# A change to a kernel

A Trainium2 kernel in raw Bass. Each change is traced through the code before it is run; then its result is given, and at the end why.

## The inputs

From the reference program:

~~~python
kernel_name = 'mk_adaln_ffn_d2_seqx_r8_0a114b'
~~~

The reference program's inputs, by name, type and shape:

~~~text
x: float32 [32, 32, 256]
cond_2048: float32 [32, 256]
L0_cond_b: float32 [256]
L0_ffn_attn_norm_w: float32 [256]
L0_ffn_q_w: float32 [2048, 256]
L0_ffn_k_w: float32 [512, 256]
L0_ffn_v_w: float32 [512, 256]
L0_ffn_o_w: float32 [256, 2048]
L0_ffn_q_norm_w: float32 [128]
L0_ffn_k_norm_w: float32 [128]
L0_ffn_ffn_norm_w: float32 [256]
L0_ffn_gate_w: float32 [8, 256]
L0_ffn_wg: float32 [8, 176, 256]
L0_ffn_wu: float32 [8, 176, 256]
L0_ffn_wd: float32 [8, 256, 176]
L1_cond_ada_w: float32 [256, 1536]
L1_cond_ada_b: float32 [1536]
L1_cond_qkv_w: float32 [256, 6144]
L1_cond_qkv_b: float32 [6144]
L1_cond_out_w: float32 [2048, 256]
L1_cond_out_b: float32 [256]
L1_cond_ffn_w1: float32 [256, 1024]
L1_cond_ffn_b1: float32 [1024]
L1_cond_ffn_w2: float32 [1024, 256]
L1_cond_ffn_b2: float32 [256]
L1_ffn_A: float32 [8, 64, 256]
L1_ffn_B: float32 [8, 256, 64]
L1_ffn_Wr: float32 [8, 256]
L1_ffn_br: float32 [8]
~~~

## The kernel

This version passes the check below. Parts that the changes do not touch are left out, as marked.

~~~python
from contextlib import ExitStack
import numpy as np
import concourse.bass as bass
from concourse import mybir
ALU = mybir.AluOpType
ACT = mybir.ActivationFunctionType
F32 = mybir.dt.float32
U32 = mybir.dt.uint32
F32R = mybir.dt.float32r
AX_X = mybir.AxisListType.X
P = 128
D = 256
DH = 128
DK = D // P
BATCH, SEQ = 32, 32
TOK = BATCH * SEQ
TILES = TOK // P
BT = P // SEQ
HQ, HKV = 16, 4
REP = HQ // HKV
BANK = 512
CHUNKS = TOK // BANK
CB = BANK // SEQ
CT = BANK // P
# ... lines 25 to 28 left out
MI = EI // P
GROUPS = HQ // 4
MLP = 4 * D
MM = MLP // P
RANK = 64
ER = NE * RANK
MR = ER // P
NADA = 6 * DK
# ... lines 37 to 41 left out
SS = 3
# ... lines 43 to 55 left out
def build_program(nc, x_tok, x_T, cond_T, cols, consts, rope_w, w_qkv0, w_o0, w_gate0, w_moe, w_ada,
                  w_attn1, w_ffn1, w_lora, w_r, out):
    with ExitStack() as ctx:
        def sb(name, shape, dt=F32):
            return ctx.enter_context(nc.sbuf_tensor(name, shape, dt))
        def sem(name):
            return ctx.enter_context(nc.semaphore(name))
# ... lines 63 to 68 left out
        ada = sb("ada", [P, NADA, BATCH])
        xT = sb("xT", [P, DK, TOK])
        yT = sb("yT", [P, DK, TOK])
# ... lines 72 to 78 left out
        strm_hi = sb("strm_hi", [P, SS, 4, P], F32R)
        strm_lo = sb("strm_lo", [P, SS, 4, P], F32R)
        raw_s = sb("raw_s", [P, SS * STREAM])
        work = sb("work", [P, 9728])
        bd = sb("bd", [P, 2, 16, BT, SEQ])
        pT = sb("pT", [P, HQ, SEQ])
        sm_s = sb("sm_s", [P, 16, SEQ])
        sm_e = sb("sm_e", [P, 16, SEQ])
# ... lines 87 to 100 left out
        ps = ctx.enter_context(nc.psum_tensor("ps", [P, 8, BANK], F32))
        comb_dram = nc.dram_tensor("comb_dram", [2, NE, TOK], F32, kind="Internal").ap()
        def c_(name, k=0, n=1):
            return col[:, COLS[name][0] + k:COLS[name][0] + k + n]
# ... lines 105 to 115 left out
        def carve(sizes):
            at, found = 0, []
# ... lines 118 to 124 left out
        PAIR = 2
# ... lines 126 to 143 left out
        qT1, kT1 = carve([4 * BANK, 4 * BANK])
        v1_ = work[:, 8 * BANK:16 * BANK]
        v1 = v1_.rearrange("p (r t n) -> p r t n", r=2, t=CT)
# ... lines 147 to 162 left out
        def flat(ap):
            return ap.rearrange("p a b -> p (a b)")
        def f32(ap):
            return ap.bitcast(F32)
        def batches(ap, n):
            return ap.rearrange("p (b l) -> p b l", b=n)
        def over(ap, n):
            return ap.unsqueeze(len(ap.shape)).broadcast_to([*ap.shape, n])
# ... lines 171 to 190 left out
        s_out1 = sem("out1")
# ... lines 192 to 202 left out
        s_piece_hi = sem("piece_hi")
        s_slice_hi = sem("slice_hi")
        s_squares = sem("squares")
        s_yrstd = sem("yrstd")
        s_s0_taken = sem("s0_taken")
# ... lines 208 to 214 stand in the diff
        s_ln2st = sem("ln2st")
        s_l2rstd = sem("l2rstd")
        s_xturn = sem("xturn")
        s_toep = sem("toep")
        s_y_act = sem("y_act")
# ... lines 220 to 242 left out
        s_xT1_copied = sem("xT1_copied")
        s_s1 = sem("s1")
        s_q1_copied = sem("q1_copied")
        s_pv1 = sem("pv1")
        s_pv1_hi = sem("pv1_hi")
        s_s1_shifted = sem("s1_shifted")
# ... lines 249 to 269 left out
        s_ada_ready = sem("ada_ready")
# ... lines 271 to 277 left out
        s_x1_ready = sem("x1_ready")
        s_z_ready = sem("z_ready")
        s_xn1_ready = sem("xn1_ready")
        s_pv1_lo = sem("pv1_lo")
# ... lines 282 to 286 left out
        s_bd1 = sem("bd1")
# ... lines 288 to 294 left out
        QK = NPROJ - 1
        ORDER = (QK - 1, *range(QK - 1), QK)
        QK_BANK = (2, 3, 0, 1, 2)
        Y_FIRST, Y_REST = slice(0, 2), slice(2, TILES)
        U = GROUPS * CHUNKS
# ... lines 300 to 303 left out
        HD = DH // 2
# ... lines 305 to 311 left out
        def parts_of(n, f):
# ... lines 313 to 315 left out
            return strm_hi[:, f % SS], strm_lo[:, f % SS]
        def conv_out(q, b, tiles):
            c, s = divmod(q, PAIR)
            rows = slice(SEQ * b, SEQ * (b + 1))
            src = ps[SEQ * q:SEQ * (q + 1), 4:8, :].rearrange("p e (i t b) -> p e i t b", i=SEQ // 2, b=BT)
            dst = hid[rows].rearrange("p t (e s i c) -> p s c e i t", e=4, s=PAIR, c=2)
            return dst[:, s, c, :, :, tiles], src[:, :, :, tiles, b]
# ... lines 323 to 328 stand in the diff
            return (s_out1, 4 * (u + 1)) if s == 3 else (s_proj1, 12 * u + 4 * (s + 1))
        @block.sync
        def _(sp):
            sp.dma_start(col[:], cols).then_inc(ld_cols, 16)
            sp.dma_start(cst[:], consts).then_inc(ld_consts, 16)
            sp.dma_start(xT[:], x_T).then_inc(ld_x, 16)
# ... lines 335 to 353 left out
            def spread(dst, layer, m, width, done_sem, s=slice(0, TOK)):
                lo, at = m * P, 0
                parts = []
                while at < P:
# ... lines 358 to 361 left out
                if len(parts) == 1:
                    e, at, n = parts[0]
                    parts = [(e, 0, n // 2), (e, n // 2, n - n // 2)]
                for e, at, n in parts:
                    sp.dma_start(dst[at:at + n, :], comb_dram[layer, e:e + 1, s].broadcast_to([n, s.stop - s.start])).then_inc(done_sem, 16)
# ... lines 367 to 388 left out
            for f in range(SS, MM + MR - 1):
                sp.wait_ge(s_slice_lo, MI + f - SS + 1)
                src = w_ffn1[f] if f < MM else w_lora[f - MM]
                sp.dma_start(raw_t[:, f % SS, 0:2 * D], src).then_inc(ld_slice[f % SS], 16)
# ... lines 393 to 405 left out
        def _(pool):
            G = nc.gpsimd
            done = [0]
            def link(ins):
                done[0] += 1
                ins.then_inc(s_pool_chain, 1)
                pool.wait_ge(s_pool_chain, done[0])
            def inv_root(dst, src, n, scale, eps, done_sem):
                link(G.tensor_scalar(dst, src, scale, eps, ALU.mult, ALU.add))
                G.tensor_tensor(dst, dst, half[:, 0:n], ALU.pow).then_inc(done_sem, 1)
            def piece_lo(i, raw, slot):
                pool.wait_ge(s_piece_hi, i + 1)
                G.tensor_tensor(flat(w_lo[:, slot]), raw, flat(f32(w_hi[:, slot])),
                                ALU.subtract).then_inc(s_piece_lo, 1)
            def slice_lo(n, f, parts, last=True):
                pool.wait_ge(s_slice_hi, n + 1)
                hi, lo = parts_of(n, f)
                ins = G.tensor_tensor(flat(lo[:, 0:parts, :]), raw_t[:, f % SS, 0:parts * P],
                                      flat(f32(hi[:, 0:parts, :])), ALU.subtract)
                if last:
                    ins.then_inc(s_slice_lo, 1)
            link(G.memset(half[:], -0.5))
            pool.wait_ge(s_toep, BT)
            for i in range(NPROJ):
                piece_lo(i, raw0(i), i)
            def stats0(t):
# ... lines 432 to 435 left out
                for a, n in ((0, HKV), (HKV, HQ)):
# ... lines 437 to 440 left out
                    dst = nrt[:, t % 2, a:a + n]
                    link(G.tensor_scalar(dst, ssq[:, t % 2, a:a + n], r, r, ALU.mult, ALU.mult))
                    link(G.tensor_scalar(dst, dst, 1.0 / DH, 1e-6, ALU.mult, ALU.add))
                    link(G.tensor_tensor(dst, dst, half[:, 0:n], ALU.pow))
                    G.tensor_scalar(nrm[:, t % 2, a:a + n], dst, r, 1.0 if a == 0 else DH ** -0.5,
# ... lines 446 to 454 stand in the diff
            def moe_slice_lo(f):
                slice_lo(f, f, 4, last=False)
                G.tensor_tensor(down_lo[:, f % SS, :], raw_t[:, f % SS, 2 * D:3 * D], f32(down_hi[:, f % SS, :]),
                                ALU.subtract).then_inc(s_slice_lo, 1)
            for f in range(SS):
# ... lines 460 to 464 left out
            def mod_lo(n, t, src, done_sem):
                pool.wait_ge(s_mod_hi, n + 1)
                G.tensor_tensor(act_lo[:, :, t * P:(t + 1) * P], src.rearrange("p (m n) -> p m n", m=DK),
                                f32(act_hi[:, :, t * P:(t + 1) * P]), ALU.subtract).then_inc(done_sem, 1)
            for c in range(CHUNKS):
                for t in range(c * CT, (c + 1) * CT + 2):
# ... lines 471 to 473 left out
                    if t >= c * CT + 2:
                        mod_lo(t - 2, t - 2, mt[:, t % 2, :], s_xn1_ready)
# ... lines 476 to 493 left out
            G.tensor_tensor(flat(strm_lo[:, MM % SS, 2:4, :]), raw_t[:, 0, 2 * D:3 * D],
                            flat(f32(strm_hi[:, MM % SS, 2:4, :])), ALU.subtract).then_inc(s_slice_lo, 1)
# ... lines 496 to 498 left out
        def _(act):
            A = nc.scalar.activation
            squares = [0]
            def square(src, n, total):
                if squares[0] >= 3:
                    act.wait_ge(s_squares, squares[0] - 2)
                A(junk[:, squares[0] % 3, 0:n], src, ACT.Square, accum_out=total).then_inc(s_squares, 1)
                squares[0] += 1
            def piece_hi(i, raw_slot, slot):
                act.wait_ge(ld_piece[raw_slot], 16 * ((i - NPROJ) // RAWS + 2))
                A(flat(w_hi[:, slot]), raw_p[:, raw_slot, :], ACT.Copy).then_inc(s_piece_hi, 1)
            def slice_hi(n, f, parts, last=True):
                uses = f // SS + 1 if n < MI else (MI - 1 - f % SS) // SS + 1 + f // SS + 1
                act.wait_ge(ld_slice[f % SS], 16 * uses)
                ins = A(flat(parts_of(n, f)[0][:, 0:parts, :]), raw_t[:, f % SS, 0:parts * P], ACT.Copy)
                if last:
                    ins.then_inc(s_slice_hi, 1)
            def moe_slice_hi(f):
                slice_hi(f, f, 4, last=False)
                A(down_hi[:, f % SS, :], raw_t[:, f % SS, 2 * D:3 * D], ACT.Copy).then_inc(s_slice_hi, 1)
# ... lines 519 to 522 left out
            act.dma_start(shifts[SEQ * (BT - 1):P, 0:run - SEQ], flat_w(BT - 1, run - SEQ)).then_inc(ld_shifts, 16)
            edge_w = bass.AP(tensor=cols.tensor, offset=cols.offset + (P - 1) * NCOLS + COLS["convw"][0] + SEQ,
                             ap=[[1, SEQ], [1, SEQ]])
            act.dma_start(shifts[SEQ * (BT - 1):P, run - SEQ:run], edge_w).then_inc(ld_shifts, 16)
            def piece0_hi(i):
                act.wait_ge(ld_piece[i] if i < RAWS else ld_late[i - RAWS], 16)
                A(flat(w_hi[:, i]), raw0(i), ACT.Copy).then_inc(s_piece_hi, 1)
            def take_conv(tiles):
                for q in range(PAIR):
                    for b in range(BT):
                        A(*conv_out(q, b, tiles), ACT.Copy).then_inc(s_y_act, 1)
            def take_y(t):
                act.wait_ge(s_ytok_T, t + 1)
                for m in range(DK):
                    A(act_hi[:, m, t * P:(t + 1) * P], ps[:, Y_BANK, m * P:(m + 1) * P], ACT.Copy,
                      scale=c_("anw", m)).then_inc(s_yhi, 1)
            def square_y(t):
                square(hid[:, t, :], D, stat[:, t:t + 1])
            def exp0(t):
                act.wait_ge(s_s0_shifted, t + 1)
                A(sm_e[:], sm_s[:], ACT.Exp).then_inc(s_e0, 1)
            def take_proj(t, k):
                n = NPROJ * t + k
                act.wait_ge(s_proj0, n + 1)
                src = ps[:, k % 4, :]
                if k == NPROJ - 1:
# ... lines 549 to 551 left out
                    A(v0[:, t % 2, :], src, ACT.Copy, scale=stat[:, 8 + t:9 + t]).then_inc(s_v0_ready, 1)
# ... lines 553 to 557 left out
                A(raw[:, k, :], src, ACT.Copy).then_inc(s_raw_ready, 1)
                if k == 0 and t >= 1:
                    exp0(t - 1)
                at = 4 * k
                for h in range(4):
                    square(src[:, h * DH:(h + 1) * DH], DH, ssq[:, t % 2, at + h:at + h + 1])
            def take_qkT(t):
                if t >= 1:
                    act.wait_ge(s_s0, t)
                for k in range(QK):
                    f = QK * t + k
                    act.wait_ge(s_qkT_in_psum, f + 1)
                    A(qkT[:, k * BANK:(k + 1) * BANK], ps[:, QK_BANK[k], :], ACT.Copy).then_inc(s_qkT_copied, 1)
# ... lines 571 to 574 left out
            def take_pv0(t):
                if t >= 1:
                    act.wait_ge(s_o0_head, HQ * t)
                for b in range(BT):
                    act.wait_ge(s_pv0, BT * t + b + 1)
# ... lines 580 to 611 left out
            A(rt[:, 2], rt[:, 1], ACT.Exp).then_inc(s_gexp, 1)
            moe_slice_hi(1)
            moe_slice_hi(2)
            def hidden_hi(n):
# ... lines 616 to 618 left out
                A(hid_hi[:, n % 2, :], hm[:, n % 3, :], ACT.Copy).then_inc(s_hm_hi, 1)
            def gate(n):
# ... lines 621 to 623 left out
                A(sg[:, n % 2, :], ps[:, 4 + 2 * (n % 2), :], ACT.Silu).then_inc(s_sg_ready, 1)
# ... lines 625 to 627 left out
            for c in range(CHUNKS):
                A(cmbT[0:NE, c * BANK:(c + 1) * BANK], ps[0:NE, 2 + c, :], ACT.Copy).then_inc(s_combT_ready, 1)
# ... lines 630 to 642 left out
            def take_x1(t):
                act.wait_ge(s_zT, t + 1)
                src = ps[:, 6 + t % 2, 0:D].rearrange("p (m n) -> p m n", m=DK)
                A(xT[:, :, t * P:(t + 1) * P], src, ACT.Copy).then_inc(s_xT1_copied, 1)
            def mod_hi(n, t, src):
                act.wait_ge(s_mod, n + 1)
                A(act_hi[:, :, t * P:(t + 1) * P], src.rearrange("p (m n) -> p m n", m=DK),
                  ACT.Copy).then_inc(s_mod_hi, 1)
            def take_proj1(u):
                j = u // CHUNKS
                for k in range(12):
# ... lines 654 to 660 left out
                    src = ps[:, n % 2, :]
                    if k < 8:
                        if k == 0 and u >= 1:
                            act.wait_ge(s_s1, u)
                        dst, b = (qT1, "bq") if k < 4 else (kT1, "bk")
                        h = k % 4
                        A(dst[:, h * BANK:(h + 1) * BANK], src, ACT.Identity,
# ... lines 668 to 685 stand in the diff
            for t in range(CT + 1):
                if t < CT:
                    take_x1(t)
                if t >= 1:
                    mod_hi(t - 1, t - 1, mt[:, (t - 1) % 2, :])
            for u in range(U + 1):
                if u < U:
# ... lines 693 to 695 left out
                if u < U:
                    act.wait_ge(s_s1_shifted, u + 1)
                    A(sm_e[:], sm_s[:], ACT.Exp, scale=DH ** -0.5).then_inc(s_e1, 1)
# ... lines 699 to 701 left out
                if u < U:
# ... lines 703 to 707 left out
                if u == U - 1:
                    act.wait_ge(s_proj1, 12 * (U - 2))
                    act.wait_ge(s_out1, 4 * (U - 2))
                    for f in range(4):
                        slice_hi(MI + f, f, 4)
            for t in range(CT):
                act.wait_ge(s_x2T, t + 1)
                A(x2s[:, t, :], ps[:, 2 + t % 2, 0:D], ACT.Copy).then_inc(s_x2s_copied, 1)
            act.wait_ge(s_out1, 4 * U)
# ... lines 717 to 720 left out
            for t in range(CT, TILES):
                act.wait_ge(s_x2T, t + 1)
                A(x2s[:, t, :], ps[:, 2 + t % 2, 0:D], ACT.Copy).then_inc(s_x2s_copied, 1)
            for n, (m, c) in enumerate(FFN):
# ... lines 725 to 730 left out
                A(g32[:, n % 2, :], ps[:, 4 + n % 4, :], ACT.Gelu, bias=c_("b1", m)).then_inc(s_gelu, 1)
# ... lines 732 to 734 left out
                A(w_hi2[:, n % 4, :], g32[:, n % 2, :], ACT.Copy).then_inc(s_ghi, 1)
                if n in (4, 6):
                    slice_hi(MI + n // 2 + 4, n // 2 + 4, 4)
                if n == 8:
                    slice_hi(MI + MM, MM, 2)
                    act.wait_ge(ld_tail, 32)
                    A(flat(strm_hi[:, MM % SS, 2:4, :]), raw_t[:, 0, 2 * D:3 * D], ACT.Copy).then_inc(s_slice_hi, 1)
                if n in (10, 12):
                    slice_hi(MI + MM + n // 2 - 4, MM + n // 2 - 4, 2)
            def x4_hi(c):
                s = slice(c * BANK, (c + 1) * BANK)
                for m in range(DK):
                    act.wait_ge(s_x4_ready, DK * c + m + 1)
                    A(act_hi[:, m, s], xT[:, m, s], ACT.Copy).then_inc(s_x4_hi, 1)
            def router_exp(c):
                act.wait_ge(s_rsh, c + 1)
                A(rt[:, 2, c * CT:(c + 1) * CT], rt[:, 1, c * CT:(c + 1) * CT], ACT.Exp).then_inc(s_rexp, 1)
            def take_ups(first, end):
                for n in range(first, end):
                    act.wait_ge(s_lora_up, n + 1)
                    A(h1[:, n, :], ps[:, 4 + n % 4, :], ACT.Copy).then_inc(s_up_copied, 1)
            def take_selT(c):
                act.wait_ge(s_selT_psum, CT * (c + 1))
                A(selT[0:NE, c * BANK:(c + 1) * BANK], ps[0:NE, c, :], ACT.Copy).then_inc(s_selT_ready, 1)
# ... lines 759 to 768 left out
        def _(dve):
            done = [0]
            V = nc.vector
            def link(ins):
                done[0] += 1
                ins.then_inc(s_dve_chain, 1)
                dve.wait_ge(s_dve_chain, done[0])
# ... lines 776 to 782 left out
            for m in range(DK):
                for c in range(CHUNKS):
                    s = slice(c * BANK, (c + 1) * BANK)
                    V.transpose(yT[:, m, s], xT[:, m, s]).then_inc(s_xturn, 1)
            dve.wait_ge(ld_shifts, 16 * (BT + 1))
            every = "p i m l -> p (i m) l"
            for r in range(4):
                i = slice(r * SEQ // 4, (r + 1) * SEQ // 4)
                n = DK * SEQ // 4
                src = shifts.rearrange("p (i m l) -> p i m l", i=SEQ, m=DK)[:, i].rearrange(every)[:, :, ::-1]
                dst = toep[:, i].rearrange("p i m s l -> p (i m) s l")
# ... lines 794 to 799 left out
            def y_lo(t):
                dve.wait_ge(s_yhi, DK * (t + 1))
                s = slice(t * P, (t + 1) * P)
                for m in range(DK):
                    V.scalar_tensor_tensor(act_lo[:, m, s], ps[:, Y_BANK, m * P:(m + 1) * P], c_("anw", m),
                                           f32(act_hi[:, m, s]), ALU.mult, ALU.subtract).then_inc(s_ylo, 1)
# ... lines 806 to 816 left out
            def rope(t):
                for k in range(QK):
                    m = QK * t + k
                    at = (k + 1) % QK
                    dve.wait_ge(s_raw_ready, QK * t + at + 1)
                    src = raw[:, at, :]
# ... lines 823 to 825 left out
                    if k == QK - 1:
                        dve.wait_ge(s_nrm_ready, 2 * t + 1)
                        link(V.tensor_tensor(kn.rearrange("p (h d) -> p h d", h=4), src.rearrange("p (h d) -> p h d", h=4),
                                             over(nrm[:, t % 2, 0:HKV], DH), ALU.mult))
                        src = kn
                        i = 2
                    s4 = src.rearrange("p (h d) -> p h d", h=4)
# ... lines 833 to 835 left out
                    V.tensor_tensor(q4, s4, rep(tables[:, i, :], 4), ALU.mult)
                    link(V.tensor_tensor(r4.rearrange(halves, x=2), s4.rearrange(halves, x=2)[:, :, ::-1, :],
                                         rep(tables[:, i + 1, :], 4).rearrange(halves, x=2), ALU.mult))
                    V.tensor_tensor(q4, q4, r4, ALU.add).then_inc(s_roped, 1)
                    dve.wait_ge(s_roped, m + 1)
            def softmax_ratio(e_sem, e_count):
                dve.wait_ge(e_sem, e_count)
                link(V.tensor_reduce(sm_d[:], sm_e[:], AX_X, ALU.add))
                link(V.reciprocal(sm_r[:], sm_d[:]))
                link(V.tensor_tensor(sm_e[:], sm_e[:], over(sm_r[:], SEQ), ALU.mult))
            def softmax0_tail(t):
                softmax_ratio(s_e0, t + 1)
                if t >= 1:
                    dve.wait_ge(s_pv0, BT * t)
# ... lines 850 to 860 stand in the diff
                V.tensor_tensor(sm_s[:], ps[:, 4, :].rearrange("p (h k) -> p h k", h=HQ),
                                over(nrm[:, t % 2, HKV:HKV + HQ], SEQ), ALU.mult).then_inc(s_s0_taken, 1)
                dve.wait_ge(s_s0_taken, t + 1)
                link(V.tensor_reduce(sm_m[:], sm_s[:], AX_X, ALU.max))
                V.tensor_tensor(sm_s[:], sm_s[:], over(sm_m[:], SEQ), ALU.subtract).then_inc(s_s0_shifted, 1)
# ... lines 866 to 871 left out
            def to_h2(t):
                dve.wait_ge(s_hnT, t + 1)
                s = slice(t * P, (t + 1) * P)
                for m in range(DK):
                    V.tensor_scalar(h2[:, m, s], ps[:, t % 3, m * P:(m + 1) * P], c_("fnw", m), None,
# ... lines 877 to 879 left out
                V.tensor_tensor(act_lo[:, :, s], h2[:, :, s], f32(act_hi[:, :, s]), ALU.subtract).then_inc(s_h2_ready, 1)
            for s in range(TILES + 1):
                if s >= 1:
                    softmax0_head(s - 1)
                    if s == TILES:
                        for t in range(3):
                            norm_h(t)
                    softmax0_tail(s - 1)
                if s < TILES:
                    rope(s)
                if s == 0:
                    dve.wait_ge(s_ada_mm, 1)
                    V.tensor_tensor(ada[:], ps[:, 4, 0:NADA * BATCH].rearrange("p (n b) -> p n b", n=NADA),
                                    over(c_("adab", 0, NADA), BATCH), ALU.add).then_inc(s_ada_ready, 1)
                    dve.wait_ge(s_ada_ready, 1)
                    for i in (DK, 4 * DK):
                        link(V.tensor_scalar(ada[:, i:i + DK, :], ada[:, i:i + DK, :], 1.0, None, ALU.add))
                if s == TILES:
                    for t in range(TILES - 2):
                        to_h2(t)
                        if t + 3 < TILES - 1:
                            norm_h(t + 3)
                if s < TILES - 1:
                    y_lo(s + 1)
                if s >= 1:
                    dve.wait_ge(s_o0_head, HQ * s)
                    dve.wait_ge(s_squares, (4 * QK + 1) * (s - 1) + 1)
                    V.tensor_tensor(hid[:, s - 1, :], ps[:, 7, 0:D], hid[:, s - 1, :], ALU.add).then_inc(s_hid_attn, 1)
# ... lines 908 to 910 left out
            def shifted(logits, bias, g=slice(0, TILES)):
                src = logits
                if bias is not None:
                    link(V.tensor_tensor(rt[:, 0, g], logits, rep(bias, g.stop - g.start), ALU.add))
                    src = rt[:, 0, g]
                link(V.tensor_reduce(bst[:, g, 0], src, AX_X, ALU.max))
                return V.tensor_tensor(rt[:, 1, g], src, over(bst[:, g, 0], NE), ALU.subtract)
            def probs(g=slice(0, TILES)):
                link(V.tensor_reduce(bst[:, g, 1], rt[:, 2, g], AX_X, ALU.add))
                link(V.reciprocal(bst[:, g, 2], bst[:, g, 1]))
                link(V.tensor_tensor(rt[:, 3, g], rt[:, 2, g], over(bst[:, g, 2], NE), ALU.mult))
                for t in range(g.start, g.stop):
                    ins = V.max(rt[:, 4, t, :], rt[:, 3, t, :])
                link(ins)
                for t in range(g.start, g.stop):
                    ins = V.max_index(ridx[:, t, :], rt[:, 4, t, :], rt[:, 3, t, :])
# ... lines 927 to 942 left out
            V.tensor_tensor(rt[:, 9], rt[:, 7], rt[:, 8], ALU.add).then_inc(s_comb, 1)
            def weigh(n):
# ... lines 945 to 952 left out
                V.tensor_tensor(hid_lo[:, n % 2, :], hm[:, n % 3, :], f32(hid_hi[:, n % 2, :]),
                                ALU.subtract).then_inc(s_hm_ready, 1)
# ... lines 955 to 965 left out
            def residual1(a):
# ... lines 967 to 970 left out
                V.tensor_tensor(xres[:, t2, :], xres[:, t2, :], hid[:, t2, :], ALU.add).then_inc(s_x1_ready, 1)
            def ln_stats(src, t, done_sem):
                link(V.bn_stats(bst[:, t, 0:6], src))
                V.bn_aggr(bst[:, t, 6:8], bst[:, t, 0:6]).then_inc(done_sem, 1)
            def ln_apply(dst, src, t, r, done_sem):
                V.tensor_scalar(dst, src, bst[:, t, 6:7], stat[:, r + t:r + t + 1], ALU.subtract,
                                ALU.mult).then_inc(done_sem, 1)
            def modulate(src, n, t, dst, ring, scale, shift, done_sem):
                four = "p (m b l) -> p m b l"
                b4 = slice(BT * t, BT * (t + 1))
                m4 = dst.rearrange(four, m=DK, b=BT)
                if t >= ring:
                    dve.wait_ge(done_sem, t - ring + 1)
                link(V.tensor_tensor(m4, src.rearrange(four, m=DK, b=BT),
                                     over(ada[:, scale * DK:(scale + 1) * DK, b4], SEQ), ALU.mult))
                V.tensor_tensor(m4, m4, over(ada[:, shift * DK:(shift + 1) * DK, b4], SEQ), ALU.add).then_inc(s_mod, 1)
            def ln1(tiles):
                a = tiles[0]
                for t in range(a, a + CT + 2):
                    if t < a + CT:
                        if t % 2 == 0:
                            residual1(t // 2)
                        dve.wait_ge(s_x1_ready, t // 2 + 1)
# ... lines 994 to 998 left out
                        ln_apply(z[:, (t - 1) % 2, :], xres[:, t - 1, :], t - 1, 32, s_z_ready)
                    if t >= a + 2:
                        dve.wait_ge(s_zT, t - 1)
                        modulate(ps[:, 4 + t % 2, 0:D], t - 2, t - 2, mt[:, t % 2, :], 2, 1, 0, s_xn1_ready)
            ln1(range(0, CT))
# ... lines 1004 to 1018 stand in the diff
                for m in range(DK):
                    dst, src = yT[:, m, c * BANK:(c + 1) * BANK], ps[:, 6 + m, :]
                    if j == 0:
                        ins = V.tensor_copy(dst, src)
                    else:
                        ins = V.tensor_tensor(dst, src, dst, ALU.add)
                    ins.then_inc(s_acc1, 1)
            def gated(acc, gate, bias, c, m):
                s = slice(c * BANK, (c + 1) * BANK)
                link(V.scalar_tensor_tensor(batches(yT[:, m, s], CB), batches(acc, CB), c_(bias, m),
                                            over(ada[:, gate * DK + m, CB * c:CB * (c + 1)], SEQ), ALU.add, ALU.mult))
                return V.tensor_tensor(xT[:, m, s], xT[:, m, s], yT[:, m, s], ALU.add)
            def residual2(c, ms):
                dve.wait_ge(s_acc1, DK * (U - CHUNKS + c + 1))
                dve.wait_ge(s_xT1_copied, TILES)
                for m in ms:
                    gated(yT[:, m, c * BANK:(c + 1) * BANK], 2, "outb", c, m).then_inc(s_x2_ready, 1)
            def hidden_lo(n):
                dve.wait_ge(s_ghi, n + 1)
                V.tensor_tensor(w_lo2[:, n % 4, :], g32[:, n % 2, :], f32(w_hi2[:, n % 4, :]),
                                ALU.subtract).then_inc(s_glo, 1)
# ... lines 1040 to 1056 left out
            for u in range(U + 1):
                if u >= 1:
                    low_heads(u - 1, (0, 1))
                if u == U:
                    residual2(0, (0,))
                if u < U:
                    softmax1_head(u)
                if u >= 1:
                    low_heads(u - 1, (2,))
                if u == U:
                    residual2(0, (1,))
# ... lines 1068 to 1075 stand in the diff
                if u >= 1:
                    add_out(u - 1)
            residual2(1, range(DK))
            norm2(1)
            for n in range(2, NF):
                hidden_lo(n)
            def router1(c):
                g = slice(c * CT, (c + 1) * CT)
                dve.wait_ge(s_rlog, CT * (c + 1))
                shifted(ps[:, c, 0:CT * NE].rearrange("p (t e) -> p t e", t=CT), c_("br", 0, NE), g).then_inc(s_rsh, 1)
# ... lines 1086 to 1088 left out
                V.scalar_tensor_tensor(rt[:, 9, g], rt[:, 7, g], 1.0 / RANK, over(rt[:, 4, g, 0], NE), ALU.mult,
                                       ALU.mult).then_inc(s_wsel, 1)
            dve.wait_ge(s_x2_ready, DK * CHUNKS)
            for c in range(CHUNKS):
                s = slice(c * BANK, (c + 1) * BANK)
# ... lines 1094 to 1098 left out
                for m in range(DK):
                    dve.wait_ge(s_x4_hi, DK * c + m + 1)
                    V.tensor_tensor(act_lo[:, m, s], xT[:, m, s], f32(act_hi[:, m, s]),
                                    ALU.subtract).then_inc(s_x4_split, 1)
            router1(1)
            def add_lora(c):
                dve.wait_ge(s_hmk_used, MR * (c + 1))
                for a in range(c * CT // 2, (c + 1) * CT // 2):
                    t2 = slice(2 * a, 2 * a + 2)
                    V.tensor_tensor(xres[:, t2, :], ps[:, (a + 2) % 4, :].rearrange("p (b n) -> p b n", b=2),
                                    xres[:, t2, :], ALU.add).then_inc(s_y_ready, 1)
# ... lines 1110 to 1120 left out
        def _(pe):
            mm = nc.tensor.matmul
# ... lines 1123 to 1133 left out
            for m in range(DK):
                for g in range(PAIR):
                    for r in range(2):
                        at = r * BANK // 2
                        for q in range(2 * PAIR):
                            c, s = divmod(q, PAIR)
                            pick = ident.rearrange("p (g s i c) -> p g s c i", g=PAIR, s=PAIR, c=2)[:, g, s, c]
                            dst = ps[SEQ * q:SEQ * (q + 1), 4 + PAIR * m + g, at:at + BANK // 2]
# ... lines 1142 to 1144 left out
            for i in range(SEQ):
# ... lines 1146 to 1148 left out
                for m in range(DK):
                    for g in range(PAIR):
                        rows = slice(2 * SEQ * g, 2 * SEQ * (g + 1))
                        at = i // 2 * BATCH
# ... lines 1153 to 1156 left out
            def conv_taken(rounds):
                pe.wait_ge(s_y_act, PAIR * BT * rounds)
                pe.wait_ge(s_y_dve, PAIR * BT * rounds)
# ... lines 1160 to 1211 left out
            def pv0(t):
# ... lines 1213 to 1216 left out
                for j in range(HKV):
                    for b in range(BT):
                        rows = slice(SEQ * b, SEQ * (b + 1))
# ... lines 1220 to 1225 left out
            def oproj(t):
                pe.wait_ge(s_pv0_copied, BT * (t + 1))
# ... lines 1228 to 1255 left out
            for s in range(TILES + 1):
                if s < TILES:
                    proj(s, range(NPROJ - 2 if s >= 1 else NPROJ))
                if s == 0:
# ... lines 1260 to 1265 left out
                    last.then_inc(s_ada_mm, 1)
# ... lines 1267 to 1292 left out
            def halves(slice_parts, part, s):
                hi, lo = slice_parts
# ... lines 1295 to 1332 left out
            def turn_z(t):
                pe.wait_ge(s_z_ready, t + 1)
                if t >= 2:
                    pe.wait_ge(s_mod, t - 1)
                    pe.wait_ge(s_xT1_copied, t - 1)
# ... lines 1338 to 1341 left out
                last.then_inc(s_zT, 1)
            def proj1(u):
                j, c = divmod(u, CHUNKS)
                s = slice(c * BANK, (c + 1) * BANK)
                pe.wait_ge(s_xn1_ready, CT * (c + 1))
# ... lines 1347 to 1357 stand in the diff
                        h = slice((k % 4) * DH, (k % 4 + 1) * DH)
                        terms = [(w_hi[:, w, m, h], w_lo[:, w, m, h], act_hi[:, m, s], act_lo[:, m, s]) for m in range(DK)]
                    else:
                        t = tokens(c * CT + k - 8)
# ... lines 1362 to 1388 stand in the diff
                i = 4 * (u // CHUNKS) + 3
                w = i % WSLOTS
                pe.wait_ge(s_pv1_lo, n + 1)
                if h == 0:
                    pe.wait_ge(s_piece_lo, NPROJ + i + 1)
                    if u >= 1:
                        pe.wait_ge(s_acc1, DK * u)
                for m in range(DK):
                    at = (h % 2) * D + m * P
                    last = split_mm(ps[:, 6 + m, :], [(w_hi[:, w, h // 2, at:at + P], w_lo[:, w, h // 2, at:at + P],
                                                       flat(strm_hi[:, n % SS]), flat(strm_lo[:, n % SS]))],
                                    start=(h == 0), stop=(h == 3))
                last.then_inc(s_out1, 1)
            def turn_x2(c):
                pe.wait_ge(s_x2_ready, DK * (c + 1))
                for t in range(c * CT, (c + 1) * CT):
                    if t >= 2:
                        pe.wait_ge(s_x2s_copied, t - 1)
                    if t in (4, 5):
                        pe.wait_ge(s_mod, TILES + t - 1)
                    for m in range(DK):
                        last = nc.tensor.transpose(ps[:, 2 + t % 2, m * P:(m + 1) * P], xT[:, m, tokens(t)], ident)
                    last.then_inc(s_x2T, 1)
# ... lines 1412 to 1427 left out
            pe.wait_ge(s_x1_ready, 1)
            for t in range(CT):
                keep_warm((14, 14, 6, 14)[t], 0)
                turn_z(t)
            keep_warm(16, 0)
            pe.wait_ge(s_x1_ready, 2)
# ... lines 1434 to 1461 stand in the diff
                keep_warm((4, 8, 8, 18)[t], 5)
            def ffn_up(n):
                m, c = FFN[n]
                s = slice(c * BANK, (c + 1) * BANK)
                if c == 0:
# ... lines 1467 to 1471 left out
            def ffn_down(n):
                m, c = FFN[n]
                pe.wait_ge(s_glo, n + 1)
                hi, lo = parts_of(MI + m, m)
                for d in range(DK):
                    last = split_mm(ps[:, 2 * c + d, :], [(hi[:, DK + d, :], lo[:, DK + d, :],
# ... lines 1478 to 1480 left out
            for n in range(NF + 2):
                if n == 3:
                    ffn_down(1)
                if n == 2:
                    pe.wait_ge(s_acc1, DK * U)
                if n < NF:
                    ffn_up(n)
                if n == 0:
                    keep_warm(14, 1)
                    turn_x2(1)
# ... lines 1491 to 1509 left out
            def lora_up(n):
# ... lines 1511 to 1518 left out
                f, part = (MM, DK) if m == MR - 1 else (MM + m, 0)
                split_mm(ps[:, 4 + n % 4, :], halves(parts_of(MI + f, f), part, s)).then_inc(s_lora_up, 1)
            def lora_down(n):
                m, c = LORA[n]
                pe.wait_ge(s_hmk_ready, n + 1)
                rows = raw_t[:, 1, 2 * D:3 * D] if m == MR - 1 else raw_t[:, (MM + m) % SS, D:2 * D]
# ... lines 1525 to 1555 left out
        np.tile(causal, (BT, 1)), np.tile(np.arange(NE), (P, 1))], axis=1).astype(np.float32)
def kernel(**inputs):
# ... lines 1558 to 1562 left out
    turn = np.roll(np.arange(DH), -(DH // 2))
# ... lines 1564 to 1604 left out
~~~

## The check

Each version is built for the chip and then run in the instruction-level simulator with its race detector on. The run must end, and the outputs must be finite and agree with the reference within bounds. A version can fail by a data race, a semaphore race, a deadlock, NaN or inf, wrong values, a read of memory that it has not written, or a refusal by the build. The simulator fills memory that was never written with NaN and refuses most reads of bytes that still belong to an earlier tile.

## Change 1, to the kernel above

~~~diff
--- before.py
+++ after.py
@@ -208,7 +208,6 @@
         s_roped = sem("roped")
         s_nrm_ready = sem("nrm_ready")
         s_ada_mm = sem("ada_mm")
-        s_bd_zero = sem("bd_zero")
         s_frstd = sem("frstd")
         s_lnst = sem("lnst")
         s_lrstd = sem("lrstd")
@@ -323,6 +322,12 @@
         def raw0(i):
             return raw_p[:, i, :] if i < RAWS else raw_x[:, i - RAWS, :]
         Y_BANK = 3
+        def heads_out(u, h):
+            n = 4 * u + h
+            at = (h // 2) * D
+            src = ps[:, 2 + 2 * (h % 2):4 + 2 * (h % 2), at:at + D].rearrange("p i (a q) -> p a i q", q=SEQ)
+            hi, lo = (w[:, n % SS].rearrange("p t (j i q) -> p (t j) i q", j=2, i=2) for w in (strm_hi, strm_lo))
+            return src, hi, lo
         def piece_free(i):
             j, s = divmod(i - WSLOTS, 4)
             u = CHUNKS * j + CHUNKS - 1
@@ -446,9 +451,6 @@
                                     ALU.mult, ALU.mult).then_inc(s_nrm_ready, 1)
             for t in range(TILES):
                 stats0(t)
-                if t == 0:
-                    pool.wait_ge(s_ada_mm, 1)
-                    G.memset(bd[:], 0.0).then_inc(s_bd_zero, 1)
             for t, n in ((0, TILES - 1), (TILES - 1, 1)):
                 pool.wait_ge(s_squares, (4 * QK + 1) * TILES + t + n)
                 inv_root(stat[:, 24 + t:24 + t + n], stat[:, 16 + t:16 + t + n], n, 1.0 / D, 1e-6, s_frstd)
@@ -668,18 +670,18 @@
                           bias=c_(b, 4 * j + h)).then_inc(s_q1_copied, 1)
                     else:
                         if k == 8 and u >= 2:
-                            act.wait_ge(s_pv1, 4 * (u - 1))
+                            act.wait_ge(s_pv1, u - 1)
                         A(v1[:, u % 2, k - 8, :], src, ACT.Copy).then_inc(s_q1_copied, 1)
                 if u == 0:
                     mod_hi(TILES - 1, TILES - 1, mt[:, 1, :])
             def take_pv1(u, heads):
                 for h in heads:
                     n = 4 * u + h
-                    act.wait_ge(s_pv1, n + 1)
+                    act.wait_ge(s_pv1, u + 1)
                     if n >= SS:
                         act.wait_ge(s_out1, n - SS + 1)
-                    A(flat(strm_hi[:, n % SS]), ps[:, 4 + n % 2, :], ACT.Identity,
-                      bias=c_("bv", 4 * (u // CHUNKS) + h)).then_inc(s_pv1_hi, 1)
+                    src, hi, _ = heads_out(u, h)
+                    A(hi, src, ACT.Identity, bias=c_("bv", 4 * (u // CHUNKS) + h)).then_inc(s_pv1_hi, 1)
             act.wait_ge(s_hm_used, NM)
             for i in range(RAWS, WSLOTS):
                 piece_hi(NPROJ + i, i % RAWS, i)
@@ -850,11 +852,9 @@
                 V.transpose(flat(pT[:]), flat(sm_e[:])).then_inc(s_bd0, 1)
             def softmax1_tail(u):
                 softmax_ratio(s_e1, u + 1)
-                if u >= 2:
-                    dve.wait_ge(s_pv1, 4 * (u - 1))
-                for b in range(BT):
-                    rows = slice(SEQ * b, SEQ * (b + 1))
-                    V.transpose(bd[rows, u % 2, :, b, :], sm_e[rows]).then_inc(s_bd1, 1)
+                if u >= 1:
+                    dve.wait_ge(s_pv1, u)
+                V.transpose(flat(pT[:]), flat(sm_e[:])).then_inc(s_bd1, 1)
             def softmax0_head(t):
                 dve.wait_ge(s_nrm_ready, 2 * t + 2)
                 dve.wait_ge(s_s0, t + 1)
@@ -1004,15 +1004,16 @@
             ln1(range(CT, TILES))
             def softmax1_head(u):
                 dve.wait_ge(s_s1, u + 1)
-                s4 = ps[:, 2, :].rearrange("p (h k) -> p h k", h=16)
+                s4 = ps[:, 0, :].rearrange("p (h k) -> p h k", h=16)
                 link(V.tensor_reduce(sm_m[:], s4, AX_X, ALU.max))
                 V.tensor_tensor(sm_s[:], s4, over(sm_m[:], SEQ), ALU.subtract).then_inc(s_s1_shifted, 1)
             def low_heads(u, heads):
                 for h in heads:
                     n = 4 * u + h
                     dve.wait_ge(s_pv1_hi, n + 1)
-                    V.scalar_tensor_tensor(flat(strm_lo[:, n % SS]), ps[:, 4 + n % 2, :], c_("bv", 4 * (u // CHUNKS) + h),
-                                           flat(f32(strm_hi[:, n % SS])), ALU.add, ALU.subtract).then_inc(s_pv1_lo, 1)
+                    src, hi, lo = heads_out(u, h)
+                    V.scalar_tensor_tensor(lo, src, c_("bv", 4 * (u // CHUNKS) + h), f32(hi), ALU.add,
+                                           ALU.subtract).then_inc(s_pv1_lo, 1)
             def add_out(u):
                 j, c = divmod(u, CHUNKS)
                 dve.wait_ge(s_out1, 4 * (u + 1))
@@ -1068,8 +1069,6 @@
                 if u >= 1:
                     low_heads(u - 1, (3,))
                 if u < U:
-                    if u == 0:
-                        dve.wait_ge(s_bd_zero, 1)
                     softmax1_tail(u)
                 if u == U:
                     norm2(0)
@@ -1347,11 +1346,15 @@
                 for k in range(12):
                     if u == 0 and k in Z_BEHIND:
                         turn_z(CT + Z_BEHIND.index(k))
+                    if k == 11 and u >= 1:
+                        pv1(u - 1)
                     n = 12 * u + k
                     i = 4 * j + k // 4
                     w = i % WSLOTS
                     if k % 4 == 0:
                         pe.wait_ge(s_piece_lo, NPROJ + i + 1)
+                    if k == 0 and u >= 1:
+                        pe.wait_ge(s_s1_shifted, u)
                     if n >= 2:
                         pe.wait_ge(s_q1_copied, n - 1)
                     if k < 8:
@@ -1362,27 +1365,35 @@
                         terms = [(act_hi[:, m, t], act_lo[:, m, t], w_hi[:, w, m, :], w_lo[:, w, m, :]) for m in range(DK)]
                     split_mm(ps[:, n % 2, :], terms).then_inc(s_proj1, 1)
             def scores1(u):
-                pe.wait_ge(s_q1_copied, 12 * u + 8)
-                if u >= 1:
-                    pe.wait_ge(s_s1_shifted, u)
+                pe.wait_ge(s_q1_copied, 12 * u + 11)
                 for h in range(4):
                     for t in range(CT):
                         for b in range(BT):
                             q = h * BANK + t * P + b * SEQ
                             k = 4 * h + t
-                            last = mm(ps[b * SEQ:(b + 1) * SEQ, 2, k * SEQ:(k + 1) * SEQ], qT1[:, q:q + SEQ],
+                            last = mm(ps[b * SEQ:(b + 1) * SEQ, 0, k * SEQ:(k + 1) * SEQ], qT1[:, q:q + SEQ],
                                       kT1[:, q:q + SEQ], start=True, stop=True)
                 last.then_inc(s_s1, 1)
-            def pv1(u, h):
-                n = 4 * u + h
-                if h == 0:
-                    pe.wait_ge(s_q1_copied, 12 * (u + 1))
-                    pe.wait_ge(s_bd1, BT * (u + 1))
-                if n >= 2:
-                    pe.wait_ge(s_pv1_lo, n - 1)
-                for t in range(CT):
-                    last = mm(ps[:, 4 + n % 2, t * P:(t + 1) * P], v1[:, u % 2, t, h * DH:(h + 1) * DH],
-                              bd[:, u % 2, 4 * h + t].rearrange("p b q -> p (b q)"), start=True, stop=True)
+            def pv1(u):
+                if u == 0:
+                    pe.wait_ge(s_xn1_ready, TILES)
+                    pe.wait_ge(s_xT1_copied, TILES)
+                    pe.wait_ge(s_x1_ready, 4)
+                pe.wait_ge(s_q1_copied, 12 * (u + 1))
+                pe.wait_ge(s_bd1, u + 1)
+                if u >= 1:
+                    pe.wait_ge(s_pv1_lo, 4 * u)
+                for pair in range(2):
+                    for t in range(CT):
+                        for turn in range(2):
+                            for b in range(BT):
+                                odd_head = (b // 2 + turn) % 2
+                                h = 2 * pair + odd_head
+                                rows = slice(SEQ * b, SEQ * (b + 1))
+                                at = pair * D + t * 2 * SEQ + (b // 2) * SEQ
+                                last = mm(ps[:, 2 + 2 * odd_head + b % 2, at:at + SEQ],
+                                          v1[rows, u % 2, t, h * DH:(h + 1) * DH], pT[rows, 4 * h + t, :],
+                                          start=True, stop=True)
                 last.then_inc(s_pv1, 1)
             def out1(u, h):
                 n = 4 * u + h
@@ -1434,28 +1445,18 @@
             for u in range(U + 1):
                 if u < U:
                     proj1(u)
-                if u == 1:
-                    pe.wait_ge(s_xn1_ready, TILES)
-                    pe.wait_ge(s_xT1_copied, TILES)
                 if u == U:
                     keep_warm(22, 3)
-                if u >= 1:
-                    pv1(u - 1, 0)
-                    pv1(u - 1, 1)
+                    pv1(u - 1)
                 if u < U:
-                    if u == 0:
-                        pe.wait_ge(s_x1_ready, 4)
                     scores1(u)
                 if u >= 1:
-                    out1(u - 1, 0)
-                    pv1(u - 1, 2)
-                    out1(u - 1, 1)
-                    pv1(u - 1, 3)
-                    out1(u - 1, 2)
-                    if u == U:
-                        pe.wait_ge(s_s1_shifted, U)
-                        turn_x2(0)
-                    out1(u - 1, 3)
+                    for h in range(4):
+                        if u == U and h == 3:
+                            pe.wait_ge(s_s1_shifted, U)
+                            pe.wait_ge(s_pv1_lo, 4 * U)
+                            turn_x2(0)
+                        out1(u - 1, h)
             pe.wait_ge(s_q1_copied, 12 * U)
             for t in range(CT):
                 turn_z2((t,))
~~~

### Trace

1. The diff in order.
   - `s_bd_zero` and the GpSimd `memset(bd)` go.
   - `heads_out(u, h)` is new: it views PSUM banks 2,3 (even h) or 4,5 (odd h), plus strm slot n%3.
   - `take_proj1` and `take_pv1` now count `s_pv1` once per unit. `take_pv1` reads through `heads_out`.
   - `softmax1_tail` writes `pT` with one transpose and one `s_bd1` increment.
   - `softmax1_head` reads bank 0 instead of 2, and `low_heads` uses `heads_out`.
   - `proj1` calls `pv1(u-1)` before k=11 and waits `s_s1_shifted` at k=0.
   - `scores1` writes bank 0.
   - `pv1(u)` does all four heads with 32-row operands into banks 2..5.
   - The main loop is reordered, and the waits on xn1, xT1 and x1 move into `pv1(0)`.

2. Removed zeroing. Does anything still read `bd`? The printed layer-1 reader becomes `pT[rows, 4 * h + t, :]`, and the printed layer-0 tail also writes `pT`. The transpose writes all 512 columns of `pT` on 128 partitions, so every byte read is written under that name. `s_bd_zero` has no printed waiter left.

3. Values. `sm_e` row 32b+q, column block k=4h+t, is transposed in 32×32 blocks, giving `pT[32b+key, k, q]`. The matmul contracts `v1[rows,...]` over the key and yields [DH, q], as the block-diagonal product did. It lands in bank 2+2·odd+b%2 at pair·256+t·64+(b//2)·32. `heads_out` takes at=(h//2)·256, a=2t+b//2, i=b%2. The destination view has j=b//2, i=b%2, so strm position t·128+b·32+q. For h=3, t=2, b=3 the write is bank 5, column 416; the read is a=5, 256+160=416. The shapes are [128,8,2,32] on all operands, with (t j) strides 128 and 64 mergeable. The mapping holds.

4. Scores in bank 0. n=12u+10 is even, so k=10 uses bank 0; its copy is count 12u+11, exactly the new wait. k=11 stays in bank 1. `proj1(u+1)` k=0 rewrites bank 0 after `s_s1_shifted >= u+1`, which follows both DVE reads. Closed. The layer boundary: the PE waits `s_x1_ready` 2 before the loop, as before, for the projection banks. Banks 2..5 are first written in `pv1(0)`, after x1_ready 4, xT1_copied 8 and xn1_ready 8.

5. Reuse of `pT` and `v1`. `softmax1_tail(1)` waits `s_pv1 >= 1`, so `pv1(0)` has read pT. `take_proj1(2)` k=8 waits `s_pv1 >= 1` before v1 slot 0, and unit 7 waits 6, meaning `pv1(5)`. The single increment sits on the last matmul; the Trainium skill's TensorE page states that matmuls complete in program order even across tiles. Closed.

6. Deadlock. `pv1(u-1)` inside `proj1(u)` needs s_bd1 u (tail u-1, which needs exp u-1 and `s_pv1` u-1) and `s_pv1_lo` 4(u-1), the low heads of unit u-2. Those need `take_pv1(u-2)`, whose head 3 needs `out1(u-2,0)`, issued in PE iteration u-1. None depends on k=11 of unit u. At the end, `turn_x2(0)` waits `s_pv1_lo` 32. Low head 31 needs hi 31, which needs `s_out1` 29, already issued as `out1(7,0)`. `residual2(0)` needs s_acc1 14, from unit 6. No cycle appears in the printed lines.

7. `keep_warm(22, 3)` at u=8. If 3 is the bank, it now holds heads of unit 6. `out1(6,3)` earlier waited `s_pv1_lo` 28, so all readers are done. The later `turn_x2(0)` into banks 2,3 waits for 32. Closed.

8. PE against itself. Banks in one t run 2,3,4,5 (rows b=0..3), then 4,5,2,3. Rows 2 and then 0 write bank 4 two matmuls apart, with no semaphore between. The PSUM page says different row tiles must not write one bank at the same time. The rotation separates neighbours by one matmul only, and completion order alone is not proof of no overlap. This stays an open hazard.

9. ACT against DVE in banks 2..5. Can ACT read head h+2 while DVE still reads head h? Before, `pv1(n)` waited `s_pv1_lo >= n-1` and ACT waited `s_pv1 >= n+1`, so hi(n+2) came after lo(n). That chain is gone: `s_pv1 >= u+1` covers four heads at once. For a middle unit, `act.wait_ge(s_s1_shifted, u + 1)` follows DVE low heads 0 and 1, and orders hi 2,3 behind them if hi 2,3 stand after the exp; those call lines are left out.

10. The last trip, u=8, skips the exp and its wait. ACT hi for n=30 waits `s_pv1 >= 8` and `s_out1 >= 28`. The latter was met by `out1(6,3)`. DVE lo for n=28 waits only `s_pv1_hi >= 29`. Both read banks 2 and 3 on all partitions: hi(30) columns 256..511, lo(28) columns 0..255. Nothing printed orders them. Likewise hi(31) waits `s_out1 >= 29`, which implies lo(28) but not lo(29), and both use banks 4 and 5.

11. Do they meet in time? lo(28) starts when hi(28) ends, while ACT runs hi(29). By the Vector page's PSUM formula 512 elements cost about (120+512)/0.96 = 658 ns, and on ScalarE (172+512)/1.2 = 570 ns. hi(30) therefore starts before lo(28) ends. The PSUM page counts ACT-read against DVE-read in one bank and quadrant as a collision even at disjoint columns. Both are reads, so no bytes are changed in a plain memory model; the fault rests on bank checking.

12. Weighing. Values, counts and deadlock close. What remains is the lost ordering between ACT reads of heads 2,3 and DVE reads of heads 0,1 in shared banks, surest in the final trip, with row tiles sharing banks behind it. The forecast is a PSUM bank conflict, with real doubt whether read against read is reported; if it is not, the version should pass.

Verdict before the run: it fails with a data race (chance of passing: 46 in 100).

### Result

The version was refused by the build.

~~~text
AssertionError: scalar_tensor_tensor: in0 lowers to [[4096, 128], [32, 8], [512, 2], [1, 32]], which has 3 free dimensions of more than one element; the compiler back end takes at most two besides the partition dimension (contiguous dimensions merge: slice or rearrange the operand so that they do, or issue one scalar_tensor_tensor per outer index) (the compiler back end: "ScalarTensorTensor instruction requires 2D or 3D inputs")
  line 1602, in kernel: build_program(nc, out=out, **aps)
  line 770, in build_program: @block.vector
  line 1060, in _: low_heads(u - 1, (0, 1))
  line 1015, in low_heads: V.scalar_tensor_tensor(lo, src, c_("bv", 4 * (u // CHUNKS) + h), f32(hi), ALU.add,
~~~

## Trying a fix

The build refuses the call in `low_heads`: `in0` has three free dimensions after the partition entry `[4096, 128]`, and `scalar_tensor_tensor` takes two. `in0` is `src` from `heads_out`. Its view `p i (a q) -> p a i q` puts the bank index `i`, step 512 and count 2, between `a`, step 32 and count 8, and `q`, step 1 and count 32, so nothing merges. The change set this off by replacing the one-bank operand. `lo` and `hi` are contiguous over 512 columns. One repair is one instruction per `i`: the source becomes 256 contiguous columns, and both stream operands have steps 64 and 1. The increment belongs on the second instruction, keeping one per head. The activation in `take_pv1` can stay: `conv_out` already gives activations three free dimensions.

~~~diff
--- before.py
+++ after.py
@@ -1013,6 +1013,8 @@
                     dve.wait_ge(s_pv1_hi, n + 1)
                     src, hi, lo = heads_out(u, h)
-                    V.scalar_tensor_tensor(lo, src, c_("bv", 4 * (u // CHUNKS) + h), f32(hi), ALU.add,
-                                           ALU.subtract).then_inc(s_pv1_lo, 1)
+                    for i in range(2):
+                        ins = V.scalar_tensor_tensor(lo[:, :, i], src[:, :, i], c_("bv", 4 * (u // CHUNKS) + h),
+                                                     f32(hi)[:, :, i], ALU.add, ALU.subtract)
+                    ins.then_inc(s_pv1_lo, 1)
             def add_out(u):
                 j, c = divmod(u, CHUNKS)
~~~

Each operand now has at most two free dimensions, and the two instructions together write all 512 columns. `s_pv1_lo` still rises once per head, after the second in-order Vector instruction, so every count holds. The remaining risk was hidden by the refusal: ACT and DVE reads of shared banks in steps 9 to 11, and the row tiles of step 8. If the check reports neither, the version should pass. Chance of passing: 70 in 100.

The patched version failed with a data race.

~~~text
PsumBankConflict: PSUM bank conflict (core 0): PE WRITE(ps) and the earlier PE WRITE(ps) both use PSUM bank 4, partitions 0-31, and nothing orders them: the earlier instruction is PE instruction #2381 and engine PE is only synchronized with PE instructions through #2366. PSUM collision: two Tensor Engine matmuls from different row tiles (stationary operands at SBUF partitions 64 and 0, tiling mode 32x128) write the same PSUM bank quadrant (partitions 0-127 and 0-127) without ordering. The PE array runs different row tiles of one tiling mode concurrently; on trn2 this is NRT error 1004 (PSUM_COLLISION) at 4 or more fp32 columns per matmul and silently wrong sums at 1-2 columns. Order the two with a semaphore wait, or put them on different banks. (neuron-cc's scheduler fences such pairs, in a pass concourse does not run; Tile serializes the accesses to each PSUM bank.)
[cut]
~~~

### A second try, on top of the first

The first fault is gone: the build passed, and a fault that it hid now shows, the one left open in step 8. The earlier PE write, #2381, and a later one share bank 4, while PE is synchronized only through #2366. The row tiles 64 and 0 fit `b` = 2 in turn 0 and `b` = 0 in turn 1, both with `odd_head` = 1. Within one turn each `b` has its own bank: 2, 3, 4, 5, then 4, 5, 2, 3. With `turn` outermost, one semaphore wait between turns therefore orders every such pair, and the layout stays. Units are already ordered through `s_pv1_lo`. The same slip between ACT and DVE, in steps 9 and 10, is mended by making hi of heads 2 and 3 wait for lo of head h-2.

~~~diff
--- before.py
+++ after.py
@@ -244,4 +244,5 @@
         s_q1_copied = sem("q1_copied")
         s_pv1 = sem("pv1")
+        s_pv1_turn = sem("pv1_turn")
         s_pv1_hi = sem("pv1_hi")
         s_s1_shifted = sem("s1_shifted")
@@ -681,4 +682,6 @@
                     if n >= SS:
                         act.wait_ge(s_out1, n - SS + 1)
+                    if h >= 2:
+                        act.wait_ge(s_pv1_lo, n - 1)
                     src, hi, _ = heads_out(u, h)
                     A(hi, src, ACT.Identity, bias=c_("bv", 4 * (u // CHUNKS) + h)).then_inc(s_pv1_hi, 1)
@@ -1386,7 +1389,10 @@
                 if u >= 1:
                     pe.wait_ge(s_pv1_lo, 4 * u)
-                for pair in range(2):
-                    for t in range(CT):
-                        for turn in range(2):
+                for turn in range(2):
+                    if turn == 1:
+                        last.then_inc(s_pv1_turn, 1)
+                        pe.wait_ge(s_pv1_turn, u + 1)
+                    for pair in range(2):
+                        for t in range(CT):
                             for b in range(BT):
                                 odd_head = (b // 2 + turn) % 2
~~~

The last matmul of turn 0 raises `s_pv1_turn` to `u + 1`, so turn 1 starts behind all four row tiles. The new semaphore takes the place of `s_bd_zero`. The ACT wait counts heads up to h-2, whose DVE work needs only earlier ACT work, so no cycle is seen. Residual risk lies in left-out lines: the call order of `take_pv1`, and what `keep_warm(22, 3)` writes in bank 3 before `pv1(7)`. Chance of passing: 83 in 100.

The patched version passed the check.

The run confirms that two `scalar_tensor_tensor` instructions per head and a wait between turns cure the faults; the patched version was not run on a chip. `pv1` gives up overlap between its turns. Neither second-try hunk was run alone, and no run reported ACT against DVE. The last forecast's "needs only earlier ACT work" is false: `add_out`, which stands before that DVE work, waits for PE's `s_out1`.

## Why change 1 failed

Neighbouring dimensions merge only where the outer step equals inner step times inner count; the build's message limits this instruction to two free dimensions. Before the change, `ps[:, 4 + n % 2, :]` was one run.

The second rule is the Trainium skill's PSUM page's: different row tiles may not write one bank at the same time, so software must order them. The old `bd` product contracted over all 128 rows, with no 32-row tiles.

On a chip. The build refuses this version, so no program exists and nothing reaches a chip.

The trace in hindsight. Step 3 went wrong. It wrote "The shapes are [128,8,2,32] on all operands", merged only the strm side and ended "The mapping holds". That `scalar_tensor_tensor` accepts such a PSUM view was assumed, so step 12 ranked possible run-time conflicts above a certain refusal.

Step 12 also put the row tiles "behind" the ACT and DVE reads. The first try's run reported exactly the pair of step 8, and never reached a verdict on steps 9 to 11. Those steps recount the missing order correctly. The patched version supplies it with `act.wait_ge(s_pv1_lo, n - 1)` for `h >= 2`, which puts hi(30) behind lo(28) and hi(31) behind lo(29).

Step 4 says too much with "Banks 2..5 are first written in `pv1(0)`": `ln1` reads `ps[:, 4 + t % 2, 0:D]` after `s_zT`, so banks 4 and 5 are written earlier in the layer. The wait on `s_xn1_ready` for `TILES` is what covers those reads.

To carry over. When a change turns a flat operand of `scalar_tensor_tensor` into a rearranged view, for example one over several PSUM banks, write out its [step, count] pairs, merge what merges, and compare the remaining free dimensions with the two that this instruction takes. When it also cuts a matmul into row tiles, list which row tiles write each bank and quadrant, and where two of them share one, find the wait between them.
